# A change to a kernel

A Trainium2 kernel in raw Bass. Each change is traced through the code before it is run; then its result is given, and at the end why.

## The inputs

From the reference program:

~~~python
kernel_name = 'mk_gps_d4_gnn_r32_71f0c4'
~~~

The reference program's inputs, by name, type and shape:

~~~text
x: float32 [625, 512]
src: int32 [10000]
dst: int32 [10000]
edge_attr_8: float32 [10000, 8]
L0_gnn_Wl0: float32 [512, 512]
L0_gnn_bl0: float32 [512]
L0_gnn_Wr0: float32 [512, 512]
L0_gnn_g0: float32 [512]
L0_gnn_b0: float32 [512]
L0_gnn_Wl1: float32 [512, 512]
L0_gnn_bl1: float32 [512]
L0_gnn_Wr1: float32 [512, 512]
L0_gnn_g1: float32 [512]
L0_gnn_b1: float32 [512]
L0_gnn_Wl2: float32 [512, 512]
L0_gnn_bl2: float32 [512]
L0_gnn_Wr2: float32 [512, 512]
L0_gnn_g2: float32 [512]
L0_gnn_b2: float32 [512]
L0_gnn_a_prelu: float32 [1]
L0_mix_w_qkv: float32 [1536, 512]
L0_mix_w_out: float32 [512, 512]
L0_mix_b_out: float32 [512]
L0_ffn_Wr0: float32 [512, 4]
L0_ffn_W1_0: float32 [4, 512, 64]
L0_ffn_b1_0: float32 [4, 64]
L0_ffn_W2_0: float32 [4, 64, 512]
L0_ffn_b2_0: float32 [4, 512]
L0_ffn_Wr1: float32 [512, 8]
L0_ffn_W1_1: float32 [8, 512, 64]
L0_ffn_b1_1: float32 [8, 64]
L0_ffn_W2_1: float32 [8, 64, 512]
L0_ffn_b2_1: float32 [8, 512]
L1_gnn_W_self1: float32 [512, 512]
L1_gnn_W_neigh1: float32 [512, 512]
L1_gnn_b1: float32 [512]
L1_gnn_W_self2: float32 [512, 512]
L1_gnn_W_neigh2: float32 [512, 512]
L1_gnn_b2: float32 [512]
L1_mix_W_in: float32 [512, 512]
L1_mix_b_in: float32 [512]
L1_mix_Wq: float32 [64, 32]
L1_mix_Wk: float32 [64, 32]
L1_mix_Wv: float32 [64, 64]
L1_mix_W_out: float32 [512, 512]
L1_mix_b_out: float32 [512]
L1_ffn_W_f: float32 [1024, 512]
L1_ffn_b_f: float32 [512]
L1_ffn_W_i: float32 [1024, 512]
L1_ffn_b_i: float32 [512]
L1_ffn_W_c: float32 [1024, 512]
L1_ffn_b_c: float32 [512]
L1_ffn_W_o: float32 [1024, 512]
L1_ffn_b_o: float32 [512]
L2_gnn_Wq: float32 [512, 512]
L2_gnn_bq: float32 [512]
L2_gnn_Wk: float32 [512, 512]
L2_gnn_bk: float32 [512]
L2_gnn_Wv: float32 [512, 512]
L2_gnn_bv: float32 [512]
L2_gnn_Wo: float32 [512, 512]
L2_gnn_bo: float32 [512]
L2_mix_w_qkv: float32 [512, 1536]
L2_mix_w_proj: float32 [512, 512]
L2_mix_b_proj: float32 [512]
L2_ffn_gate_w: float32 [8, 512]
L2_ffn_w1: float32 [8, 512, 128]
L2_ffn_b1: float32 [8, 128]
L2_ffn_w2: float32 [8, 128, 512]
L2_ffn_b2: float32 [8, 512]
L2_ffn_sw1: float32 [512, 512]
L2_ffn_sb1: float32 [512]
L2_ffn_sw2: float32 [512, 512]
L2_ffn_sb2: float32 [512]
L3_gnn_W1: float32 [512, 256]
L3_gnn_b1: float32 [256]
L3_gnn_W2: float32 [256, 512]
L3_gnn_b2: float32 [512]
L3_gnn_Wg: float32 [512, 256]
L3_gnn_att_src: float32 [2, 128]
L3_gnn_att_dst: float32 [2, 128]
L3_gnn_bias_g: float32 [256]
L3_gnn_W3: float32 [256, 512]
L3_gnn_b3: float32 [512]
L3_mix_Wq: float32 [512, 512]
L3_mix_bq: float32 [512]
L3_mix_Wk: float32 [512, 512]
L3_mix_bk: float32 [512]
L3_mix_Wv: float32 [512, 512]
L3_mix_bv: float32 [512]
L3_mix_Wo: float32 [512, 512]
L3_mix_bo: float32 [512]
L3_mix_gamma: float32 [512]
L3_mix_beta: float32 [512]
L3_ffn_router_w: float32 [512, 8]
L3_ffn_router_b: float32 [8]
L3_ffn_Wi: float32 [8, 512, 2048]
L3_ffn_Wh: float32 [8, 512, 2048]
L3_ffn_b: float32 [8, 2048]
L3_ffn_Wo: float32 [8, 512, 512]
L3_ffn_bo: float32 [8, 512]
~~~

## The kernel

This version passes the check below. Parts that the changes do not touch are left out, as marked.

~~~python
from contextlib import ExitStack
import concourse.bass as bass
from concourse import mybir
F32 = mybir.dt.float32
BF16 = mybir.dt.bfloat16
F16 = mybir.dt.float16
I32 = mybir.dt.int32
U32 = mybir.dt.uint32
ALU = mybir.AluOpType
ACT = mybir.ActivationFunctionType
AX_X = mybir.AxisListType.X
LAST = 8
DONE = {1: "L0.done", 2: "F1.y", 3: "L1.done", 4: "L1f.hs", 5: "L2.done", 6: "L2f.eo1", 7: "L3.done", 8: "L3f.y7"}
N = 625
NT = 5
R = N // NT
D = 512
KC = D // 128
E = 10000
ET = 80
EP = E // ET
H = 8
# ... lines 23 to 28 stand in the diff
GX_FROM = (0, 40, 80, 120, 160, 202, 244, 286, 326, 366, 406, 448, 490, 532, 574, 616, N)
GX_STEPS = 42
GX_TILES = len(GX_FROM) - 1
GX_BASE = GX_FROM[:-2] + (N - GX_STEPS,)
GX_LEN = tuple(b - a for a, b in zip(GX_FROM[:-2], GX_FROM[1:-1])) + (GX_STEPS,)
GX_HOMES = 14
ROWS = {
    1: ["L0_gnn_bl0", "L0_gnn_g0", "L0_gnn_b0", "L0_gnn_bl1", "L0_gnn_g1", "L0_gnn_b1",
        "L0_gnn_bl2", "L0_gnn_g2", "L0_gnn_b2", "L0_mix_b_out"],
    2: ["L0_ffn_b1_0", "L0_ffn_b1_1"],
    3: ["L1_gnn_b1", "L1_gnn_b2", "L1_mix_b_out"],
    5: ["L2_gnn_bv", "L2_gnn_bo", "L2_mix_b_proj"],
    6: ["L2_ffn_sb2"],
    7: ["L3_gnn_b3", "L3_mix_bk", "L3_mix_bv", "L3_mix_bo", "L3_mix_gamma", "L3_mix_beta",
        "L3_gnn_bias_g", "L3_gnn_att_src", "L3_gnn_att_dst"],
    8: ["L3_ffn_router_b"],
}
ROW_HALVES = sorted(ROWS)
NROWS = max(len(x) for x in ROWS.values())
EBIAS = {2: ["L0_ffn_b2_0", "L0_ffn_b2_1"], 6: ["L2_ffn_b2"], 8: ["L3_ffn_bo"]}
COLS = [("L1_mix_b_in", 4),
        ("L2_ffn_b1", 8), ("L2_ffn_sb1", 4), ("L3_gnn_b1", 2), ("L3_gnn_b2", 4), ("L3_mix_bq", 4),
        ("L3_ffn_b", 128), ("L2_gnn_bq", 4), ("L2_gnn_bk", 4), ("a_prelu", 1)]
COL_AT, _n = {}, 0
for _name, _k in COLS:
    COL_AT[_name] = _n
    _n += _k
NCOLS = _n
WEIGHTS = [
    ("L0_gnn_Wl0", 4, 512, "L0.conv0"), ("L0_gnn_Wr0", 4, 512, "L0.conv0"),
    ("L0_wq", 4, 512, "L0.q"), ("L0_wk", 4, 512, "L0.k"), ("L0_wv", 4, 512, "L0.v"),
    ("L0_gnn_Wl1", 4, 512, "L0.conv1"), ("L0_gnn_Wr1", 4, 512, "L0.conv1"),
    ("L0_gnn_Wl2", 4, 512, "L0.conv2"), ("L0_gnn_Wr2", 4, 512, "L0.conv2"),
    ("L0_wo", 4, 512, "L0.out"),
    ("L0_ffn_W1_0", 4, 256, "F0.h"), ("L0_ffn_W2_0", 2, 512, "F0.y"),
    ("L0_ffn_W1_1", 4, 512, "F1.h"), ("L0_ffn_W2_1", 4, 512, "F1.y"),
# ... lines 65 to 68 left out
    ("L1_wx_i", 4, 512, "L1f.gx"), ("L1_wx_f", 4, 512, "L1f.gx"),
    ("L1_wx_o", 4, 512, "L1f.gx"), ("L1_wx_c", 4, 512, "L1f.gx"),
# ... lines 71 to 87 left out
TILES = [
# ... lines 89 to 103 left out
    ("L1f.xnT", 5, "A", 4), ("sort.ind", 1, "V", 4), ("sort.deg", 1, "V", 4), ("L1f.gx", 20, "V", 4), ("L1f.hs", 5, "V", 4),
# ... lines 105 to 121 left out
MADE = [
# ... lines 123 to 129 left out
    ("L0.xn", 5, 1), ("L0f.xn", 5, 2), ("L1.xn", 5, 3), ("L1f.xn", 5, 4), ("L2.xn", 5, 5), ("L2f.xn", 5, 6),
# ... lines 131 to 136 left out
    ("sort.srcdeg", 1, 4), ("L1f.scaled", 8, 4), ("L1f.halfbias", 1, 4),
    ("L1f.gxhi", 20, 4), ("L1f.gxrest", 20, 4), ("L1f.gxmid", 20, 4), ("L1f.gxlow", 20, 4), ("sort.offs", 2, 4), ("sort.place", 2, 4), ("sort.table", 1, 4),
# ... lines 139 to 150 left out
def network(nc, io, last):
    tiles = [t for t in TILES if t[3] <= last]
    first, evac_at, evacs = {}, {}, {"A": 0, "V": 0}
    g = 0
    for name, k, who, _ in tiles:
        first[name] = (g, k)
# ... lines 157 to 161 left out
    for name, k, half in MADE:
        if half <= last:
# ... lines 164 to 167 left out
    weights = [w for w in WEIGHTS if halves[w[3]] <= last]
    weight_at = {w[0]: n for n, w in enumerate(weights)}
    with ExitStack() as ctx:
        def sb(name, shape, dt=F32):
            return ctx.enter_context(nc.sbuf_tensor(name, shape, dt))
        def sem(name):
            return ctx.enter_context(nc.semaphore(name))
        PS = ctx.enter_context(nc.psum_tensor("PS", [128, SLOTS, 1024], F32))
        PSF = PS[:, :, :].rearrange("p s n -> p (s n)")
        ring = sb("ring", [128, RING, 2048])
        BUF = sb("BUF", [128, 10 * 2560])
        X = sb("X", [128, NT, D])
# ... lines 180 to 206 left out
        ls_pr = sb("ls_pr", [128, 2, 4])
        ls_c = sb("ls_c", [128, 2, 2])
        ls_th = sb("ls_th", [128, 2, 2])
        ls_turn = sb("ls_turn", [128, 2, 8, 32])
        pick = sb("pick", [128, N], BF16)
        picked = sb("picked", [128, 1], BF16)
        def B(n, count=1):
            return BUF[:, n * 2560:(n + count) * 2560]
        def rowsof(ap, w=D):
            return ap[0:R, 0:NT * w].rearrange("p (t f) -> p t f", t=NT)
        def colsof(ap, k=KC):
            return ap[:, 0:k * N].rearrange("p (c n) -> p c n", c=k)
        tile_full = sem("tile_full")
        evac = {"A": sem("evacuated_by_act"), "V": sem("evacuated_by_dve")}
        made_sem = {kind: sem(kind + "_ready") for kind in made_n}
        weight_in = [sem(f"weight_in{s}") for s in range(RING)]
        consts_in = sem("consts_in")
        blocks_in = sem("blocks_in")
        x_in = sem("x_in")
        edges_in = sem("edges_in")
        rows_in = sem("rows_in")
        ebias_in = sem("ebias_in")
        out_done = sem("out_done")
        dve_step = sem("dve_step")
        act_step = sem("act_step")
        pool_step = sem("pool_step")
        l1_hot = sem("l1_hot")
        l1_used = sem("l1_used")
        ls_full = [sem(f"ls_full{f}") for f in range(2)]
        ls_turned = [sem(f"ls_turned{f}") for f in range(2)]
        ls_turned_o = [sem(f"ls_turned_o{f}") for f in range(2)]
        ls_sig = [sem(f"ls_sig{f}") for f in range(2)]
        ls_out_gate = [sem(f"ls_out_gate{f}") for f in range(2)]
        ls_prod = [sem(f"ls_prod{f}") for f in range(2)]
        ls_cell = [sem(f"ls_cell{f}") for f in range(2)]
        ls_tanh = [sem(f"ls_tanh{f}") for f in range(2)]
        wh_in = sem("wh_in")
        ls_h = [sem(f"ls_h{f}") for f in range(2)]
        ls_blank = sem("ls_blank")
        ls_used = sem("ls_used")
        ls_picked = sem("ls_picked")
        ls_state = [sem(f"ls_state{f}") for f in range(2)]
        bias_in = sem("bias_in")
        gx_out = [sem(f"gx_out{u}") for u in range(2)]
        gx_first = sem("gx_first")
        gx_rest = sem("gx_rest")
        gx_late = sem("gx_late")
        ls_kept = sem("ls_kept")
        rk_keys = sem("rk_keys")
        rk_far = sem("rk_far")
        rk_hot = sem("rk_hot")
        rk_cum = sem("rk_cum")
        rk_pos = sem("rk_pos")
        rk_put = sem("rk_put")
        rk_all = sem("rk_all")
        attr_in = sem("attr_in")
        pad_out = sem("pad_out")
        scattered = [[sem(f"scattered{k}_{u}") for u in range(2)] for k in range(3)]
        sorted1_in = sem("sorted1_in")
        sorted_in = sem("sorted_in")
        dense_filled = sem("dense_filled")
        carry_out = sem("carry_out")
        carry_in = sem("carry_in")
        dense_in = [sem("dense_in0"), sem("dense_in1")]
        at_score = sem("at_score")
        at_biased = sem("at_biased")
        at_max = sem("at_max")
        at_exp = sem("at_exp")
        at_turned = sem("at_turned")
        at_copied = sem("at_copied")
        at_y = sem("at_y")
        sorted1_d = nc.dram_tensor("edges_by_dst", (E, 10), F32).ap()
        sorted_d = nc.dram_tensor("edges_by_cell", (E + 2, 10), F32).ap()
        dense_d = nc.dram_tensor("cell_bias", (N * N + E, H), F32).ap()
        carry_d = [nc.dram_tensor(f"carry{k}", (EP, 16), F32).ap() for k in range(2)]
        gx_d = nc.dram_tensor("gate_inputs", (N, 3, 4 * D), BF16).ap()
        state_d = [nc.dram_tensor(f"state{k}", (H, EP + 1), F32).ap() for k in range(2)]
        block = ctx.enter_context(nc.Block())
        def full(stage, i):
            return tile_full, first[stage][0] + i + 1
        def evacd(stage, i=None):
            g0, k = first[stage]
            who, n = evac_at[g0 + (k - 1 if i is None else i)]
            return evac[who], n
# ... lines 291 to 294 left out
        def slot(stage, i):
            return PS[:, (first[stage][0] + i) % SLOTS, :]
        def bank(stage, i):
            return slot(stage, i)[:, 0:512]
        def half_done(half):
            return evacd(DONE[half]) if DONE[half] in first else made(DONE[half])
# ... lines 301 to 308 left out
        def took(ins, stage, i):
            emitted[stage] = emitted.get(stage, 0) + 1
            assert emitted[stage] == i + 1
            ins.then_inc(evac[evac_at[first[stage][0] + i][0]], 1)
# ... lines 313 to 388 left out
        ls_sum = [[PS[:, 2 * u, 512 * f:512 * f + 256] for f in range(2)] for u in range(2)]
        gx_bias = BUF[:, 15360:15360 + 4 * D]
        gx_x = BUF[:, 17408:17408 + 4 * D].rearrange("p (u n) -> p u n", u=4)
        gx_parts = [BUF[:, 19456 + 3072 * u:22528 + 3072 * u].bitcast(BF16).rearrange("p (k n) -> p k n", k=3)
# ... lines 393 to 396 left out
        def gx_load(eng, g, signal):
            k = 3 * GX_LEN[g]
            eng.dma_start(BUF[:, gx_at[g % GX_HOMES]:gx_at[g % GX_HOMES] + 1024].bitcast(BF16)[0:k, :],
                          gx_d[GX_BASE[g]:GX_BASE[g] + GX_LEN[g], :, :].rearrange("t k c -> (t k) c")).then_inc(signal, 16)
        @block.sync
        def _(sp):
            with nc.allow_non_contiguous_dma("layouts"):
                sp.dma_start(src_i[0:EP, :, :], io["edges"]).then_inc(edges_in, 16)
                sp.dma_start(X[0:R, :, :], io["x"].rearrange("(t p) f -> p t f", p=R)).then_inc(x_in, 16)
                sp.dma_start(cols[:, :], io["cols"]).then_inc(consts_in, 16)
                sp.dma_start(wr[:, :, :, :], io["routers"]).then_inc(consts_in, 16)
                def sort_transfers():
                    sp.wait_ge(*made("sort.fill"))
                    for t in range(NT):
                        sp.dma_start(dense_d[t * R * N:(t + 1) * R * N, :].rearrange("c h -> (c h)").rearrange(
                                         "(r j w) -> r j w", r=R, j=10),
                                     far[0:R, :].unsqueeze(1).to_broadcast([R, 10, 500])).then_inc(dense_filled, 16)
                    for u in range(2):
                        sp.wait_ge(scattered[0][u], 8 * ET)
                    sp.dma_start(table[0:EP, :, :], sorted1_d.rearrange("(t p) c -> p t c", p=EP)).then_inc(sorted1_in, 16)
                    sp.wait_ge(pad_out, 32)
                    sp.wait_ge(rk_all, 2 * ET)
                    for u in range(2):
                        sp.wait_ge(scattered[1][u], 8 * ET)
                    sp.dma_start(sorted_e[0:EP, 1:ET + 1, :],
                                 sorted_d[1:E + 1, :].rearrange("(p t) c -> p t c", t=ET)).then_inc(sorted_in, 16)
                    sp.dma_start(sorted_e[0:EP, 0, :],
                                 sorted_d[0:E, :].rearrange("(p t) c -> p t c", t=ET)[:, 0, :]).then_inc(sorted_in, 16)
                    sp.dma_start(sorted_e[0:EP, ET + 1, :],
                                 sorted_d[2:E + 2, :].rearrange("(p t) c -> p t c", t=ET)[:, ET - 1, :]).then_inc(sorted_in, 16)
                    for k in range(2):
                        sp.wait_ge(*made("sort.car", k + 1))
                        sp.dma_start(carry_d[k], carry[k]).then_inc(carry_out, 16)
                        sp.wait_ge(carry_out, 32 * k + 16)
                        sp.dma_start(turned[k][0], carry_d[k][:, 0:H].rearrange("p h -> h p")).then_inc(carry_in, 16)
                        if k == 0:
                            sp.dma_start(turned[k][1], carry_d[k][:, H:H + 1].rearrange("p h -> h p").to_broadcast([H, EP])
                                         ).then_inc(carry_in, 16)
                        else:
                            sp.dma_start(turned[k][1], carry_d[k][:, H:2 * H].rearrange("p h -> h p")).then_inc(carry_in, 16)
                        sp.wait_ge(*made("sort.state", k + 1))
                        sp.dma_start(state_d[k], state[k]).then_inc(carry_out, 16)
                        sp.wait_ge(carry_out, 32 * k + 32)
                        sp.dma_start(came[k], state_d[k][:, 0:EP].rearrange("h p -> p h")).then_inc(carry_in, 16)
# ... lines 441 to 453 stand in the diff
                    if name == "L2_wq":
                        sp.wait_ge(*full("L1.out", NT - 1))
                        for q in range(4):
                            sp.dma_start(ls_w[:, q, :, :], io["L1_wh"][:, q, :, :]).then_inc(wh_in, 16)
                        gate_inputs()
                    if name == "L2_gnn_Wk":
                        sort_transfers()
                    if n >= RING:
                        old = weights[n - RING][3]
# ... lines 463 to 471 stand in the diff
            st.done(nc.gpsimd.memset(ident[:, :], 0.0))
            st.done(nc.gpsimd.memset(ones[:, :], 1.0))
            st.done(nc.gpsimd.memset(row_stage[0:1, :], -1.0))
            st.done(nc.gpsimd.memset(ctxd[:, :, :], 0.0))
            st.done(nc.gpsimd.memset(ksd[:, :, :], 0.0))
            st.done(nc.gpsimd.iota(iota[:, :], [[1, N]], base=0, channel_multiplier=0,
                                   allow_small_or_imprecise_dtypes=True))
            st.done(nc.gpsimd.iota(rev8[:, :], [[-1, 8]], base=8, channel_multiplier=0,
                                   allow_small_or_imprecise_dtypes=True))
            st.after()
            pool.dma_start(sorted_d[0:1, :], row_stage[0:1, :]).then_inc(pad_out, 16)
            pool.dma_start(sorted_d[E + 1:E + 2, :], row_stage[0:1, :]).then_inc(pad_out, 16)
            make(nc.gpsimd.affine_select(out=ident[:, :], in_=ident[:, :], compare_op=ALU.not_equal, fill=1.0,
                                         base=0, pattern=[[-1, 128]], channel_multiplier=1), "pre.consts")
            def mins(layer):
                tq, tk = colsof(tmpB), rowsof(tmpB)
                for c in range(KC):
                    pool.wait_ge(*evacd(layer + ".q", c))
                    make(nc.gpsimd.tensor_scalar(tq[:, c, :], qT[:, c, :], 0.0, None, ALU.min), layer + ".qmin")
                pool.wait_ge(*made(layer + ".qfm"))
                for t in range(NT):
                    pool.wait_ge(*evacd(layer + ".k", t))
                    make(nc.gpsimd.tensor_scalar(tk[:, t, :], kR[:, t, :], 0.0, None, ALU.min), layer + ".kmin")
            def load_rows(half):
                if half > 1:
                    pool.wait_ge(*half_done(half - 1))
                k = len(ROWS[half]) * D
                j = ROW_HALVES.index(half)
                pool.dma_start(rows[:, :, :].rearrange("p a b -> p (a b)")[:, 0:k],
                               io["rows"][j:j + 1, 0:k].to_broadcast([128, k])).then_inc(rows_in, 16)
                if half in EBIAS:
                    j = sorted(EBIAS).index(half)
                    pool.dma_start(eb[:, :, :], io["ebias"][j]).then_inc(ebias_in, 16)
            load_rows(1)
            rk = nc.gpsimd
            mins("L0")
            if last >= 2:
                load_rows(2)
            if last >= 3:
                st.done(nc.gpsimd.memset(duo[:, :], 0.0))
                st.after()
                with nc.allow_non_contiguous_dma("blocks"):
                    for h in range(2):
                        p = 64 * h
                        pool.dma_start(bdq[p:p + 64, 32 * h:32 * h + 32], io["L1_mix_Wq"]).then_inc(blocks_in, 16)
                        for c in range(2):
                            pool.dma_start(bdk[p:p + 64, c, 64 * c + 32 * h:64 * c + 32 * h + 32],
                                           io["L1_mix_Wk"]).then_inc(blocks_in, 16)
                        pool.dma_start(bdv[p:p + 64, p:p + 64], io["L1_mix_Wv"]).then_inc(blocks_in, 16)
                load_rows(3)
            if last >= 4:
                pool.wait_ge(*half_done(3))
                pool.dma_start(gx_bias, io["gx_bias"].to_broadcast([128, 4 * D])).then_inc(bias_in, 16)
                st.done(nc.gpsimd.memset(pick[:, :], 1.0))
                st.done(nc.gpsimd.memset(rest, 1.0))
                st.done(nc.gpsimd.memset(tri, 1.0))
                st.done(nc.gpsimd.memset(row0, 0.0))
                make(nc.gpsimd.memset(far, -BIG), "sort.fill")
                st.after()
                st.done(nc.gpsimd.memset(row0[0:1, :], 1.0))
                st.done(nc.gpsimd.affine_select(out=tri, in_=tri, compare_op=ALU.is_gt, fill=0.0, base=0,
                                                pattern=[[1, EP]], channel_multiplier=-1))
                st.done(nc.gpsimd.affine_select(out=rest, in_=rest, compare_op=ALU.is_gt, fill=0.0, base=1,
                                                pattern=[[-1, EP]], channel_multiplier=1))
                for g in range(GX_TILES):
                    a, b, s0 = GX_FROM[g], GX_FROM[g + 1], GX_FROM[g] - GX_BASE[g]
                    st.done(nc.gpsimd.affine_select(out=pick[:, a:b], in_=pick[:, a:b], compare_op=ALU.is_gt, fill=0.0,
                                                    base=1 - 3 * s0, pattern=[[-3, b - a]], channel_multiplier=1))
                st.after()
                for g in range(GX_TILES):
                    a, b, s0 = GX_FROM[g], GX_FROM[g + 1], GX_FROM[g] - GX_BASE[g]
                    ins = nc.gpsimd.affine_select(out=pick[:, a:b], in_=pick[:, a:b], compare_op=ALU.is_gt, fill=0.0,
                                                  base=3 + 3 * s0, pattern=[[3, b - a]], channel_multiplier=-1)
                    if g < GX_TILES - 1:
                        st.done(ins)
                    else:
                        make(ins, "sort.consts")
                pool.wait_ge(bias_in, 16)
                make(nc.gpsimd.tensor_scalar(gx_bias[:, 0:3 * D], gx_bias[:, 0:3 * D], 0.5, None, ALU.mult), "L1f.halfbias")
                pool.wait_ge(*evacd("L1f.gx"))
                pool.dma_start(attr[0:EP, :], io["attr"]).then_inc(attr_in, 16)
                def scatter_all(k, to, at, row):
                    for i in range(ET):
                        u = i % 2
                        pool.wait_ge(ls_turned[1], LS_SCATTER[k] + i + 1)
                        if i >= 2:
                            pool.wait_ge(scattered[k][u], 16 * (i // 2))
                        pool.indirect_dma_start(to, bass.IndirectOffsetOnAxis(ap=at[0:EP, i:i + 1], axis=0),
                                                row[0:EP, i, :], None).then_inc(scattered[k][u], 16)
# ... lines 561 to 568 stand in the diff
                pool.wait_ge(*made("sort.place", 1))
                pool.wait_ge(*made("sort.table"))
                scatter_all(0, sorted1_d, place, table)
                pool.wait_ge(*made("sort.place", 2))
                scatter_all(1, sorted_d, place, table)
                pool.wait_ge(dense_filled, 16 * NT)
                make(nc.gpsimd.iota(e_far, [[1, ET]], base=N * N, channel_multiplier=ET,
                                    allow_small_or_imprecise_dtypes=True), "sort.far")
                pool.wait_ge(*made("sort.cell"))
                scatter_all(2, dense_d, e_cell, e_bias)
            if last >= 5:
                load_rows(5)
                mins("L2")
                for t in range(NT):
                    if t == 0:
                        pool.wait_ge(*evacd("L2.num"))
                    elif t == 1:
                        pool.wait_ge(*full("L2.oT", NT - 1))
                    else:
                        pool.wait_ge(at_biased, H * (t - 1))
                    pool.dma_start(dense[t % 2].rearrange("p c h -> p (c h)"),
                                   dense_d[t * R * N:(t + 1) * R * N, :].rearrange("(r c) h -> r (c h)", r=R)
                                   ).then_inc(dense_in[t % 2], 16)
            if last >= 6:
                load_rows(6)
            if last >= 7:
                load_rows(7)
                pool.wait_ge(*made("L3.sd"))
                mins("L3")
            if last >= 8:
                load_rows(8)
        @block.tensor
        def _(pe):
            def begin(stage, i):
                g = first[stage][0] + i
                if g >= SLOTS:
                    who, n = evac_at[g - SLOTS]
# ... lines 606 to 748 left out
            if last >= 2:
# ... lines 750 to 757 left out
            if last >= 3:
# ... lines 759 to 810 left out
                                  for t in range(NT)])
                ins.then_inc(tile_full, 1)
                pe.wait_ge(*made("L1.kvd"))
                pe.wait_ge(*evacd("L1.kv"))
                pe.wait_ge(*evacd("L1.qT"))
                for t in range(NT):
                    o = begin("L1.num", t)
                    for g2 in range(2):
                        ins = nc.tensor.matmul(o[0:R, 256 * g2:256 * g2 + 256], mqT[:, g2, t * R:(t + 1) * R],
                                               kvd[:, g2, :], start=True, stop=True)
                    ins.then_inc(tile_full, 1)
                turn_rows("L1.oT", rowsof(B(8)), lambda t: pe.wait_ge(*evacd("L1.num", t)))
                pe.wait_ge(*evacd("L1.oT"))
                pe.wait_ge(*weight_ready("L1_mix_W_out"))
                dense_rows("L1.out", [(colsof(B(9)), weight("L1_mix_W_out"))])
            if last >= 4:
                turn_rows("L1f.xnT", xn, lambda t: pe.wait_ge(*made("L1f.xn", t + 1)))
                o = begin("sort.ind", 0)
                for a, b in ((0, 512), (512, N)):
                    ins = mm_all(o[0:R, a:b], [(ones[0:R, 0:R], AC[0:R, t, a:b]) for t in range(NT)])
                ins.then_inc(tile_full, 1)
                o = begin("sort.deg", 0)
                pe.wait_ge(*made("sort.srcdeg"))
                for t in range(NT):
                    ins = nc.tensor.matmul(o[0:R, 128 * t:128 * t + R], small[0:R, t:t + 1].to_broadcast([R, R]),
                                           ident[0:R, 0:R], start=True, stop=True)
                ins.then_inc(tile_full, 1)
                for gname in "oifc":
                    pe.wait_ge(*weight_ready("L1_wx_" + gname))
                for t in range(NT):
                    pe.wait_ge(*evacd("L1f.xnT", t))
                    for j, gname in enumerate("oifc"):
                        o = begin("L1f.gx", 4 * t + j)
                        mm_all(o[0:R, 0:D], [(lx[:, c, t * R:(t + 1) * R], weight("L1_wx_" + gname)[:, c, :])
                                             for c in range(KC)]).then_inc(tile_full, 1)
                pe.wait_ge(*evacd("L1f.gx"))
                pe.wait_ge(*made("L1f.scaled"))
                pe.wait_ge(*made("sort.offs", 1))
                pe.wait_ge(*made("sort.consts"))
                pe.wait_ge(ls_blank, 4)
                def step(t, u, g):
                    def seed(f):
                        k = 3 * GX_LEN[g]
                        for q in range(4):
                            nc.tensor.matmul(ls_sum[u][f][32 * q:32 * q + 1, :], picked[0:k, :],
                                             gx_tile[g][0:k, q, 2 * f:2 * f + 2, :, :].rearrange("p u j n -> p j u n"),
                                             start=True, stop=False, skip_group_check=True)
                    def add(f, c):
                        for q in range(4):
                            ins = nc.tensor.matmul(ls_sum[u][f][32 * q:32 * q + 1, :].rearrange("p (j n) -> p j n", j=4),
                                                   ls_hid[:, c:c + 1], ls_half[:, q, c, :, f, :],
                                                   start=False, stop=(c == KC - 1), skip_group_check=True)
                        return ins
                    pe.wait_ge(ls_picked, t + 1)
                    seed(0)
                    seed(1)
                    pe.wait_ge(ls_h[0], t * 2 + 1)
                    add(0, 0)
                    add(1, 0)
                    pe.wait_ge(ls_h[0], t * 2 + 2)
                    add(0, 1)
                    pe.wait_ge(ls_h[1], t * 2 + 1)
                    add(0, 2)
                    pe.wait_ge(ls_h[1], t * 2 + 2)
                    add(0, 3).then_inc(ls_full[0], 1)
                    add(1, 1).then_inc(ls_used, 1)
                    add(1, 2)
                    add(1, 3).then_inc(ls_full[1], 1)
                def stretches(a, b):
                    for g in range(GX_TILES):
                        lo, hi = max(a, GX_FROM[g]), min(b, GX_FROM[g + 1])
                        if lo < hi:
                            yield lo, hi, g
                def gx_ready(lo, g):
                    if lo == GX_FROM[g]:
                        if g == 0:
                            pe.wait_ge(gx_first, 3 * 16)
                        if g == 3:
                            pe.wait_ge(gx_rest, 16 * (GX_HOMES - 3))
# ... lines 890 to 932 left out
                for t in range(NT):
                    o = begin("L1f.hs", t)
# ... lines 935 to 938 left out
            if last >= 5:
# ... lines 940 to 1003 left out
            if last >= 6:
# ... lines 1005 to 1028 left out
            if last >= 7:
# ... lines 1030 to 1082 left out
            if last >= 8:
# ... lines 1084 to 1101 left out
        def _(act):
# ... lines 1103 to 1151 left out
            if last >= 2:
# ... lines 1153 to 1156 left out
                copy_rows("F0.y", lambda t: rowsof(B(4))[:, t, :])
                copy_turned("F1.xT", colsof(B(5)))
                exp_small("F1", 8)
                copy_probs("F1.pT", 8)
                copy_turned("F1.hT", colsof(B(3), 4), 4)
            if last >= 3:
                copy_turned("L1.xnT", xnT)
                copy_cols("L1.agg0", lambda c: agT[:, c, :], KC)
                act.wait_ge(consts_in, 2 * 16)
                cb = COL_AT["L1_mix_b_in"]
                copy_cols("L1.xm", lambda c: colsof(B(6))[:, c, :], KC, ACT.Identity,
                          bias=lambda c: cols[:, cb + c:cb + c + 1])
                mqR, mkT = rowsof(B(7), 256), colsof(B(8), 2)
                mkR = B(7)[0:R, 1280:2560].rearrange("p (t f) -> p t f", t=NT)
                for t in range(NT):
                    act.wait_ge(*evacd("L1.mq", t))
                    make(nc.scalar.activation(mqR[:, t, :], mqR[:, t, :], ACT.Exp), "L1.pexp")
                copy_cols("L1.mk", lambda c: mkT[:, c, :], 2)
                copy_rows("L1.mv", lambda t: rowsof(B(9))[:, t, :])
                act.wait_ge(*made("L1.kneg"))
                for c in range(2):
                    make(nc.scalar.activation(mkT[:, c, :], mkT[:, c, :], ACT.Exp, bias=small[:, 12 + c:13 + c],
                                              accum_out=small[:, 14 + c:15 + c]), "L1.kexps")
                copy_turned("L1.hT", hT)
                copy_cols("L1.agg1", lambda c: agT[:, c, :], KC)
                copy_turned("L1.qT", colsof(B(6), 2), 2)
                copy_rows("L1.kR", lambda t: mkR[:, t, :], 256)
                copy_rows("L1.num", lambda t: rowsof(B(8))[:, t, :])
                copy_turned("L1.oT", colsof(B(9)))
            if last >= 4:
                copy_turned("L1f.xnT", lx)
                def gx_mid(i):
                    t, j = i // 4, i % 4
                    act.wait_ge(*made("L1f.gxrest", i + 1))
                    make(nc.scalar.activation(gx_parts[t % 2][0:R, 1, D * j:D * j + D], gx_x[0:R, i % 4, :], ACT.Copy),
                         "L1f.gxmid")
# ... lines 1193 to 1199 stand in the diff
                    if i:
                        gx_mid(i - 1)
                    if i == 8:
                        act.wait_ge(wh_in, 64)
                    if 8 <= i < 16 and i % 2 == 0:
                        q = (i - 8) // 2
                        make(nc.scalar.activation(ls_w[:, q, :, 0:384], ls_w[:, q, :, 0:384], ACT.Copy, scale=0.25), "L1f.scaled")
                        make(nc.scalar.activation(ls_w[:, q, :, 384:512], ls_w[:, q, :, 384:512], ACT.Copy, scale=0.5), "L1f.scaled")
                gx_mid(4 * NT - 1)
                def gates(f, t):
                    act.wait_ge(ls_turned[f], t + 1)
                    nc.scalar.activation(ls_gate[:, f, 0:6], ls_turn[:, f, 2:8, 0], ACT.Tanh).then_inc(ls_sig[f], 1)
                    act.wait_ge(ls_turned_o[f], t + 1)
                    nc.scalar.activation(ls_gate[:, f, 8:10], ls_turn[:, f, 0:2, 0], ACT.Tanh).then_inc(ls_out_gate[f], 1)
                def cell(f, t):
                    act.wait_ge(ls_prod[f], t + 1)
                    for c in range(2):
                        nc.scalar.activation(ls_th[:, f, c:c + 1], ls_pr[:, f, c:c + 1], ACT.Tanh, scale=0.5,
                                             bias=ls_pr[:, f, 2 + c:3 + c]).then_inc(ls_tanh[f], 1)
                def keep(t):
                    act.wait_ge(ls_h[1], t * 2 + 4)
                    nc.scalar.activation(ls_out[:, :, bass.ds(t, 1)].rearrange("p c o -> p (c o)"), ls_hid[:, :],
                                         ACT.Copy).then_inc(ls_kept, 1)
                def pick_step(t):
                    act.wait_ge(ls_full[0], t)
                    nc.scalar.activation(picked[:, :], pick[:, bass.ds(t, 1)], ACT.Copy).then_inc(ls_picked, 1)
                def step(t, last=False):
                    if not last:
                        pick_step(t + 1)
                    gates(0, t)
                    cell(0, t)
                    gates(1, t)
                    cell(1, t)
                    keep(t)
                act.wait_ge(*made("sort.consts"))
                nc.scalar.activation(picked[:, :], pick[:, 0:1], ACT.Copy).then_inc(ls_picked, 1)
# ... lines 1236 to 1274 left out
            if last >= 5:
# ... lines 1276 to 1305 left out
            if last >= 6:
# ... lines 1307 to 1313 left out
            if last >= 7:
# ... lines 1315 to 1342 left out
            if last >= 8:
# ... lines 1344 to 1355 left out
        def _(dve):
# ... lines 1357 to 1389 left out
            Xr = X[0:R, :, :]
# ... lines 1391 to 1592 left out
            if last >= 2:
# ... lines 1594 to 1603 left out
            if last >= 3:
# ... lines 1605 to 1652 left out
            if last >= 4:
# ... lines 1654 to 1656 left out
                norm_x("L1f")
# ... lines 1658 to 1675 left out
                    st.after()
                    st.done(V.tensor_copy(offs_i, offs))
                    st.after()
                    st.done(V.tensor_scalar(offs_i, offs_i, 8, 8, ALU.logical_shift_right, ALU.logical_shift_left))
                    st.after()
                    st.done(V.tensor_copy(offs_hi[k], offs_i))
                    st.after()
                    make(V.tensor_tensor(offs_lo[k], offs, offs_hi[k], ALU.subtract), "sort.offs")
                    dve.wait_ge(*made("sort.offs", k + 1))
                def gx_rest_of(i):
                    t, j = i // 4, i % 4
                    dve.wait_ge(*made("L1f.gxhi", i + 1))
                    make(V.tensor_tensor(gx_x[0:R, i % 4, :], gx_x[0:R, i % 4, :], gx_parts[t % 2][0:R, 0, D * j:D * j + D],
                                         ALU.subtract), "L1f.gxrest")
                def gx_low(i):
                    t, j = i // 4, i % 4
                    dve.wait_ge(*made("L1f.gxmid", i + 1))
                    make(V.tensor_tensor(gx_parts[t % 2][0:R, 2, D * j:D * j + D], gx_x[0:R, i % 4, :],
                                         gx_parts[t % 2][0:R, 1, D * j:D * j + D], ALU.subtract), "L1f.gxlow")
                dve.wait_ge(*made("L1f.halfbias"))
                for i in range(4 * NT):
                    t, j = i // 4, i % 4
                    dve.wait_ge(*full("L1f.gx", i))
                    if i >= 4:
                        dve.wait_ge(*made("L1f.gxlow", i - 3))
                    o, b = bank("L1f.gx", i)[0:R, :], gx_bias[0:R, D * j:D * j + D]
                    if j < 3:
                        ins = V.scalar_tensor_tensor(gx_x[0:R, i % 4, :], o, 0.5, b, ALU.mult, ALU.add)
                    else:
                        ins = V.tensor_tensor(gx_x[0:R, i % 4, :], o, b, ALU.add)
                    took(ins, "L1f.gx", i)
                    if i == 5:
                        offsets(0, cnt_dst)
                    if i == 9:
                        offsets(1, cnt)
                    if i >= 1:
# ... lines 1712 to 1717 stand in the diff
                def rank_place(i, u):
                    dve.wait_ge(rk_hot, i + 1)
                    dve.wait_ge(rk_cum, i + 1)
                    V.tensor_tensor_reduce(out=junk, in0=hot_rank[u], in1=PS[0:EP, 1, 0:N], scale=1.0, scalar=0.0,
                                           op0=ALU.mult, op1=ALU.add, accum_out=small[0:EP, 42 + u:43 + u]).then_inc(rk_pos, 1)
                def rank_put(i, u):
                    dve.wait_ge(rk_pos, i + 1)
                    V.tensor_copy(place_f[0:EP, bass.ds(i, 1)], small[0:EP, 42 + u:43 + u]).then_inc(rk_put, 1)
                def turn(f, t, u):
                    dve.wait_ge(ls_full[f], t + 1)
                    V.transpose(ls_turn[:, f, 2:8, :], ls_sum[u][f][:, 64:256].rearrange("p (g n) -> p g n", g=6)
                                ).then_inc(ls_turned[f], 1)
                def turn_o(f, t, u):
                    dve.wait_ge(ls_full[f], t + 1)
                    V.transpose(ls_turn[:, f, 0:2, :], ls_sum[u][f][:, 0:64].rearrange("p (g n) -> p g n", g=2)
                                ).then_inc(ls_turned_o[f], 1)
                def product(f, t):
                    dve.wait_ge(ls_sig[f], t + 1)
                    dve.wait_ge(ls_state[f], t + 1)
                    V.scalar_tensor_tensor(ls_pr[:, f, :], ls_gate[:, f, 0:4], 1.0, ls_gate[:, f, 4:8],
                                           ALU.add, ALU.mult).then_inc(ls_prod[f], 1)
                def cell(f, t):
                    dve.wait_ge(ls_prod[f], t + 1)
                    V.scalar_tensor_tensor(ls_c[:, f, :], ls_pr[:, f, 0:2], 0.5, ls_pr[:, f, 2:4],
                                           ALU.mult, ALU.add).then_inc(ls_cell[f], 1)
                def halve(f, t):
                    dve.wait_ge(ls_cell[f], t + 1)
                    V.tensor_scalar(ls_gate[:, f, 6:8], ls_c[:, f, :], 0.5, None, ALU.mult).then_inc(ls_state[f], 1)
                def hidden(f, c, t):
                    if c == 0:
                        dve.wait_ge(ls_out_gate[f], t + 1)
                    if (f, c) == (0, 0):
                        dve.wait_ge(ls_kept, t + 1)
                        dve.wait_ge(ls_used, t + 1)
                    dve.wait_ge(ls_tanh[f], t * 2 + (c + 1))
                    V.scalar_tensor_tensor(ls_hid[:, 2 * f + c:2 * f + c + 1], ls_gate[:, f, 8 + c:9 + c], 1.0,
                                           ls_th[:, f, c:c + 1], ALU.add, ALU.mult).then_inc(ls_h[f], 1)
                def step(t, u, between=None):
                    turn(0, t, u)
                    turn_o(0, t, u)
                    product(0, t)
                    cell(0, t)
                    hidden(0, 0, t)
                    turn(1, t, u)
                    hidden(0, 1, t)
                    turn_o(1, t, u)
                    halve(0, t)
                    product(1, t)
                    cell(1, t)
                    if between:
                        between()
# ... lines 1769 to 1777 stand in the diff
                            step(it * 4 + (t0 + 2 * u), 0)
                            rank_place(it * 2 + (ET * k + u), u)
                            step(it * 4 + (t0 + 2 * u + 1), 1, lambda: rank_put(it * 2 + (ET * k + u), u))
                def steps(a, b):
                    with dve.Fori(0, (b - a) // 2) as it:
                        for u in range(2):
                            step(it * 2 + (a + u), u)
                    if (b - a) % 2:
                        step(b - 1, 0)
                def shared(ap):
                    return ap.unsqueeze(1).to_broadcast([EP, H, ap.shape[1]])
                def spread_out(ap):
                    return ap.unsqueeze(2).to_broadcast([EP, H, ET])
                V.tensor_copy(keys[0:EP, 0:ET], ids[0:EP, 1, :]).then_inc(rk_keys, 1)
                rank_pass(0, 0)
                dve.wait_ge(rk_put, ET)
                dve.wait_ge(attr_in, 16)
                make(V.tensor_copy(place[0:EP, :], place_f[0:EP, 0:ET]), "sort.place")
                st.done(V.tensor_copy(table[0:EP, :, 0:2], ids[0:EP, :, :].rearrange("p j t -> p t j")))
                st.after()
                make(V.tensor_copy(table[0:EP, :, 2:10], attr[0:EP, :].rearrange("p (t c) -> p t c", c=8)), "sort.table")
                steps(2 * ET, LS_B)
                dve.wait_ge(sorted1_in, 16)
                V.tensor_copy(keys[0:EP, ET:2 * ET], table[0:EP, :, 0]).then_inc(rk_keys, 1)
                rank_pass(1, LS_B)
                dve.wait_ge(rk_put, 2 * ET)
                make(V.tensor_scalar(place[0:EP, :], place_f[0:EP, ET:2 * ET], 1.0, None, ALU.add), "sort.place")
                steps(LS_B + 2 * ET, LS_Q[0])
                dve.wait_ge(sorted_in, 48)
                st.done(V.scalar_tensor_tensor(e_key, sorted_e[0:EP, :, 0], float(N), sorted_e[0:EP, :, 1], ALU.mult, ALU.add))
                st.done(V.tensor_copy(by_head(eb_h), sorted_e[0:EP, 1:ET + 1, 2:10].rearrange("p t h -> p h t")))
                st.done(V.memset(e_zero, 0.0))
                st.after()
                st.done(V.tensor_tensor(e_same, e_key[:, 1:ET + 2], e_key[:, 0:ET + 1], ALU.is_equal))
                st.after()
                st.done(V.tensor_scalar(e_pen, e_same, 1.0, BIG, ALU.subtract, ALU.mult))
# ... lines 1814 to 1872 left out
                for t in range(NT):
                    dve.wait_ge(*full("L1f.hs", t))
                    took(V.scalar_tensor_tensor(Xr[:, t, :], bank("L1f.hs", t)[0:R, :], 0.5, Xr[:, t, :],
                                                ALU.mult, ALU.add), "L1f.hs", t)
                    dve.wait_ge(*evacd("L1f.hs", t))
                    measure(Xr, t)
            if last >= 5:
# ... lines 1880 to 1915 left out
            if last >= 6:
# ... lines 1917 to 1945 left out
            if last >= 7:
# ... lines 1947 to 2040 left out
            if last >= 8:
# ... lines 2042 to 2072 left out
        for name, k in [m[:2] for m in MADE if m[2] <= last] + [t[:2] for t in tiles]:
            assert emitted.get(name, 0) == k, name
def kernel(**inputs):
# ... lines 2076 to 2146 left out
    io, fed = {}, {}
    for name, v in arrays.items():
        v = np.ascontiguousarray(v)
        fed["in_" + name] = v
        io[name] = nc.dram_tensor("in_" + name, v.shape, mybir.dt.from_np(v.dtype), kind="ExternalInput").ap()
    io["out"] = nc.dram_tensor("result", (N, D), F32, kind="ExternalOutput").ap()
    network(nc, io, LAST)
    r = run(nc, [fed], core_ids=[0])
    return r.results[0]["result"]
~~~

## The check

Each version is built for the chip and then run in the instruction-level simulator with its race detector on. The run must end, and the outputs must be finite and agree with the reference within bounds. A version can fail by a data race, a semaphore race, a deadlock, NaN or inf, wrong values, a read of memory that it has not written, or a refusal by the build. The simulator fills memory that was never written with NaN and refuses most reads of bytes that still belong to an earlier tile.

## Change 1, to the kernel above

~~~diff
--- before.py
+++ after.py
@@ -23,6 +23,7 @@
 BIG = 1.0e30
 RING = 4
 SLOTS = 4
+ROW_SPLIT = ((0, 112), (112, R))
 LS_B = 250
 LS_Q = (498, 508, 518, 528, 538)
 LS_SCATTER = (2 * ET, LS_B + 2 * ET, LS_Q[4])
@@ -441,13 +442,15 @@
                 def gate_inputs():
                     for t in range(NT):
                         sp.wait_ge(*made("L1f.gxlow", 4 * t + 4))
-                        sp.dma_start(gx_d[t * R:(t + 1) * R, :, :], gx_parts[t % 2][0:R, :, :]).then_inc(gx_out[t % 2], 16)
+                        for a, b in ROW_SPLIT:
+                            sp.dma_start(gx_d[t * R + a:t * R + b, :, :], gx_parts[t % 2][a:b, :, :]
+                                         ).then_inc(gx_out[t % 2], 16)
                         if t == 0:
-                            sp.wait_ge(gx_out[0], 16)
+                            sp.wait_ge(gx_out[0], 32)
                             for g in range(3):
                                 gx_load(sp, g, gx_first)
-                    sp.wait_ge(gx_out[0], 48)
-                    sp.wait_ge(gx_out[1], 32)
+                    sp.wait_ge(gx_out[0], 96)
+                    sp.wait_ge(gx_out[1], 64)
                     for g in range(3, GX_HOMES):
                         gx_load(sp, g, gx_rest)
                 for n, (name, k, w, user) in enumerate(weights):
@@ -463,9 +466,11 @@
                         sp.wait_ge(*full(old, first[old][1] - 1))
                     sp.dma_start(ring[:, n % RING, 0:k * w].rearrange("p (k w) -> p k w", k=k),
                                  io[name]).then_inc(weight_in[n % RING], 16)
-            sp.wait_ge(*half_done(last))
-            sp.dma_start(io["out"].rearrange("(t p) f -> p t f", p=R), X[0:R, :, :]).then_inc(out_done, 16)
-            sp.wait_ge(out_done, 16)
+            for t in range(NT):
+                sp.wait_ge(*evacd("L3f.y7", t))
+                for a, b in ROW_SPLIT:
+                    sp.dma_start(io["out"][t * R + a:t * R + b, :], X[a:b, t, :]).then_inc(out_done, 16)
+            sp.wait_ge(out_done, 32 * NT)
         @block.gpsimd
         def _(pool):
             st = Steps(pool, pool_step)
@@ -561,8 +566,8 @@
                     for u in range(2):
                         pool.wait_ge(scattered[k][u], 8 * ET)
                 pool.wait_ge(pad_out, 32)
-                pool.wait_ge(gx_out[0], 48)
-                pool.wait_ge(gx_out[1], 32)
+                pool.wait_ge(gx_out[0], 96)
+                pool.wait_ge(gx_out[1], 64)
                 pool.wait_ge(ls_turned[1], GX_FROM[2] + 2)
                 for g in range(GX_HOMES, GX_TILES):
                     gx_load(pool, g, gx_late)
@@ -1193,7 +1198,7 @@
                 for i in range(4 * NT):
                     t, j = i // 4, i % 4
                     if t >= 2 and j == 0:
-                        act.wait_ge(gx_out[t % 2], 16 * (t // 2))
+                        act.wait_ge(gx_out[t % 2], 32 * (t // 2))
                     act.wait_ge(*evacd("L1f.gx", i))
                     make(nc.scalar.activation(gx_parts[t % 2][0:R, 0, D * j:D * j + D], gx_x[0:R, i % 4, :], ACT.Copy),
                          "L1f.gxhi")
@@ -1712,6 +1717,11 @@
                         gx_rest_of(i - 1)
                     if i >= 2:
                         gx_low(i - 2)
+                    home = (first["L1f.gx"][0] + i) % SLOTS
+                    if i >= 4 * NT - SLOTS and home % 2 == 0:
+                        dve.wait_ge(*evacd("L1f.gx", i))
+                        for f in range(2):
+                            V.memset(ls_sum[home // 2][f], 0.0).then_inc(ls_blank, 1)
                 gx_rest_of(4 * NT - 1)
                 gx_low(4 * NT - 2)
                 gx_low(4 * NT - 1)
@@ -1769,9 +1779,6 @@
                     hidden(1, 0, t)
                     hidden(1, 1, t)
                     halve(1, t)
-                for u in range(2):
-                    for f in range(2):
-                        V.memset(ls_sum[u][f], 0.0).then_inc(ls_blank, 1)
                 def rank_pass(k, t0):
                     with dve.Fori(0, ET // 2) as it:
                         for u in range(2):
~~~

### Trace

1. The diff, in order.
   - `ROW_SPLIT = ((0,112),(112,R))`, with R = 125.
   - `gate_inputs` on sync: each `gx_d` store becomes two, and `gx_out` targets become 32, 96 and 64.
   - Output store on sync: one DMA of X becomes ten, each pair gated by `evacd("L3f.y7", t)`; `out_done` target 160.
   - Pool: waits of 96 and 64 before `gx_late` loads.
   - ACT: `gx_out` wait becomes `32 * (t // 2)` in the gxhi loop.
   - DVE: the four `ls_sum` memsets move into the gx loop, keyed by `home`; the old block is removed. This touches PSUM slots 0 and 2 and `ls_blank`.

2. Shapes of the split. The pieces are rows 0..111 and 112..124, which make 125 with no gap or overlap. For t=0 the stores cover `gx_d` rows 0..111 and 112..124; for t=2, rows 250..361 and 362..374; for t=4, rows 500..611 and 612..624, and N = 625. The source `gx_parts[u][a:b,:,:]` has 3072 fp32 words = 6144 bf16 = 3 × 2048 per partition, matching (3, 4*D). Both sides are [112,3,2048] or [13,3,2048]. Partitions move through dim 0 only and the last dim is contiguous. The dtype is BF16 on both sides, so no cast is asked of this queue. The Trainium skill's DMA page picks k from the slowest dim, giving 16 engines for 112 and 13 for 13; the sequencer writes the other 3 increments of the second, so each DMA still adds 16.

3. Counts on `gx_out`. Index 0 gets t=0,2,4: 3 × 2 × 16 = 96. Index 1 gets t=1,3: 64. Both final targets on sync and on pool match these totals.

4. Can an intermediate target be met by a later DMA's increments? The same skill page warns that two DMAs in flight sharing a semaphore can fill each other's count. Target 32 on index 0 is the sum of both pieces of t=0. The t=2 stores wait `made("L1f.gxlow", 12)`, which needs gxmid and gxhi of t=2, and ACT produces gxhi 8 only after `act.wait_ge(gx_out[0], 32)`. So t=2 cannot add before t=0 is full. For t=3, ACT waits `gx_out[1] >= 32`, the whole of t=1. For t=4 it waits 64, the whole of t=0 and t=2, and the t=4 stores follow gxlow 20. Within a pair, only the full pair sum is ever waited for, so the increments form closed groups and no partial value is used.

5. Is the buffer reuse covered? gxhi at t=2 overwrites `gx_parts[0]`, which the two t=0 stores read; 32 covers both. DVE's gxlow writes and ACT's gxmid writes of t=2 follow gxhi of t=2 through gxrest and gxmid, hence follow that wait too.

6. Is the first reload of `gx_d` covered? `gx_load` for g=0,1,2 reads rows 0..39, 40..79 and 80..119. Rows 112..119 come from the second piece, which the wait of 32 includes. Loads g=3..13 follow 96 and 64 on sync, and the pool's late loads follow the same on its own queue. No reader keeps an old value among the printed waits.

7. Output. Before, `half_done(8)` was `evacd("L3f.y7")`, the last tile. Now for t=0 the wait is for the evacuation count of y7 tile 0, and for t=4 the former final condition. The DMA reads `X[a:b, t, :]`, 512 fp32 per row, into `io["out"][t*R+a : t*R+b, :]`; this is the same map as `(t p) f -> p t f`. Later evacuations touch other t columns of X, if y7 tile t writes X[:, t]. The y7 table entry and its evacuation are in left-out lines, so that mapping, and whether another X write follows tile t's increment, cannot be confirmed. The printed L1f.hs evacuation has the form `took(... Xr[:, t, :] ...)`, which shows the convention. Ten DMAs × 16 = 160 = `32 * NT`; the end wait is exact.

8. Memset placement. `i >= 4*NT - SLOTS` means i = 16..19. These four consecutive tiles occupy slots that cover 0,1,2,3 once each whatever `first["L1f.gx"][0]` is. Home 0 gives `ls_sum[0]`, home 2 gives `ls_sum[1]`; each emits f=0,1. The total on `ls_blank` is 4, as `pe.wait_ge(ls_blank, 4)` needs. `ls_sum[u][f]` is `PS[:, 2*u, 512*f:512*f+256]`, so slot 2u equals the home slot. The index is right.

9. Does a memset destroy a gx tile not yet read? The memset comes after `took(ins, "L1f.gx", i)` and `dve.wait_ge(*evacd("L1f.gx", i))`, so the read of that slot's first bank has completed. Slot i is not refilled by gx: i+4 is at least 20, past the stage. The next tiles are L1f.hs, begun after the recurrence. PE may be writing tiles 17..19 meanwhile, but those are in other slots; each slot is 1024 fp32, two whole 2 KiB banks, so no bank is shared.

10. What about the slot's second bank, cleared for f=1? gx writes only `o[0:R, 0:D]`, 512 columns. Earlier users such as sort.ind (columns 512..624) and sort.deg (t=4 at 512..636) were followed in the slot by gx tiles whose `begin` waits on their evacuation, and DVE waited `full` of the current tile. Any older ACT reader is thus ordered before the memset through PE.

11. Does PE touch slots 0 or 2 before the blanking is complete? After gx it waits `evacd("L1f.gx")`, scaled, offs, consts, then `ls_blank` 4, with seeds after that. The recurrence matmuls write partition 32q only; the other partitions read by `V.transpose` need the zeros, and all 128 partitions × 256 columns are still cleared. PE's gx matmul into a slot precedes its memset by `full`, so nothing overwrites the zeros.

12. Deadlock? The new DVE wait is for DVE's own just-issued evacuation, always reachable. PE needs `ls_blank` only after its gx matmuls. gx_rest and gx_low stay in order, and no ACT or sync wait is on `ls_blank`. The offsets calls run at i=5 and i=9, before the first memset. The memset writes fp32 to PSUM on VectorE, a legal 4-byte write.

13. Weighing. The riskiest printed access is the earlier clearing of `ls_sum`, closed by `dve.wait_ge(*evacd("L1f.gx", i))` together with the slot identity `home // 2`. The remaining uncertainty is the unprinted y7 evacuation. The counts all agree, so the forecast is that the version passes.

Verdict before the run: it passes the check (chance of passing: 91 in 100).

### Result

The version passed the check. It also gave the right result on a Trainium2 chip.

## Why change 1 passed

A near version read memory that it had not written, or went out of bounds:

~~~text
RuntimeError: Attempt to read data for psum tensor PS (id: 1) accessed memory that's partially uninitialized
~~~

From that version to this one:

~~~diff
--- before.py
+++ after.py
@@ -244,4 +244,5 @@
         wh_in = sem("wh_in")
         ls_h = [sem(f"ls_h{f}") for f in range(2)]
+        ls_blank = sem("ls_blank")
         ls_used = sem("ls_used")
         ls_picked = sem("ls_picked")
@@ -852,4 +853,5 @@
                 pe.wait_ge(*made("sort.offs", 1))
                 pe.wait_ge(*made("sort.consts"))
+                pe.wait_ge(ls_blank, 4)
                 def step(t, u, g):
                     def seed(f):
@@ -1716,4 +1718,9 @@
                     if i >= 2:
                         gx_low(i - 2)
+                    home = (first["L1f.gx"][0] + i) % SLOTS
+                    if i >= 4 * NT - SLOTS and home % 2 == 0:
+                        dve.wait_ge(*evacd("L1f.gx", i))
+                        for f in range(2):
+                            V.memset(ls_sum[home // 2][f], 0.0).then_inc(ls_blank, 1)
                 gx_rest_of(4 * NT - 1)
                 gx_low(4 * NT - 2)
~~~

The easiest place to break was the blanking of `ls_sum`. The seed and add matmuls write one partition per quadrant, `ls_sum[u][f][32 * q:32 * q + 1, :]`, yet `V.transpose` in `turn` and `turn_o` reads all 128 partitions. The memset supplies the other bytes. The near version has neither the memsets nor the wait on `ls_blank`, and it stops with a read of PS that is "partially uninitialized". The message names no instruction; the transpose is the likely reader. The gx tiles cannot fill in, since they write only `o[0:R, 0:D]`: 125 partitions and the first bank of each slot.

Moving the memsets into the gx loop is safe because i = 16..19 visits each slot once, so homes 0 and 2 give 2 × 2 = 4 increments, the value of `pe.wait_ge(ls_blank, 4)`. `dve.wait_ge(*evacd("L1f.gx", i))` puts each memset after the last read of that gx tile, and no later gx tile returns to the slot.

The deciding rule, that a VectorE read of PSUM needs every byte it covers written, comes from the check's description and the message. The split stores hold by counts: 32 per tile, 96 and 64 in total, and 160 for the output.

The trace in hindsight. The forecast was right. Steps 8, 9 and 11 decided it: the four memsets fall on the right slots, after the last gx read and before the first seed, and they still clear the partitions that the matmuls leave alone. Step 7 rested on left-out lines for the `L3f.y7` evacuation and for any later write to X; the simulator pass and the right result on the chip settle that doubt for this version. Step 10 also leaned on left-out earlier users of the second bank, and the pass showed no race there.

To carry over. When a PSUM memset is moved or dropped ahead of a transpose that reads whole 32-partition blocks, check which partitions and columns the matmuls really write. Check too that the memset follows the last reader of that slot and is counted before the first matmul of the new use.
